# Two-half pipelining of the layer norms and the expert stage in `project_and_experts`

A Trainium2 kernel in raw Bass, reviewed for correctness before it was run.

## The reference

~~~python
import numpy as np
import jax
import jax.numpy as jnp
def _softmax(x, axis=-1):
    return jax.nn.softmax(x, axis=axis)
def _gelu(x):
    return jax.nn.gelu(x, approximate=True)
def _silu(x):
    return jax.nn.silu(x)
def _sigmoid(x):
    return jax.nn.sigmoid(x)
def _layernorm(x, axis=-1, eps=1e-05):
    m = jnp.mean(x, axis=axis, keepdims=True)
    v = jnp.var(x, axis=axis, keepdims=True)
    return (x - m) / jnp.sqrt(v + eps)
def _scatter_add(tgt, idx, src, axis=0):
    return tgt.at[idx].add(src)
def _segment_sum(src, seg, n):
    return jax.ops.segment_sum(src, seg, n)
kernel_name = 'mk_decoder_postln_d1_seqx_r8_240588'
def setup_inputs(seed: int=0):
    np.random.seed(seed)
    _w = jnp.asarray
    def _rec_inputs():
        import jax
        import jax.numpy as jnp
        _rk = jax.random.key(seed)
        x = -0.000125 + 0.9999 * jax.random.normal(jax.random.fold_in(_rk, 1), (4, 256, 256), jnp.float32)
        _lenS = 256 - jax.random.randint(jax.random.fold_in(_rk, 7), (4,), 0, max(1, 256 // 4) + 1, jnp.int32)
        _lenS2 = 256 - jax.random.randint(jax.random.fold_in(_rk, 8), (4,), 0, max(1, 256 // 4) + 1, jnp.int32)
        itok_BxS_13_99985 = jax.random.randint(jax.random.fold_in(_rk, 11), (4, 256), 13, 99986, jnp.int32)
        _ctx_2048P = jax.random.normal(jax.random.fold_in(_rk, 12), (4, 16, 256), jnp.float32)
        _ctx_2048c = jax.random.dirichlet(jax.random.fold_in(_rk, 512), 0.3 * jnp.ones((16,), jnp.float32), (4, 256))
        _ctx_2048t = jnp.einsum('bsk,bkd->bsd', _ctx_2048c, _ctx_2048P)
        _ctx_2048t = _ctx_2048t * jax.lax.rsqrt(jnp.mean(jnp.square(_ctx_2048t)) + 1e-12) * 0.953939
        ctx_2048 = 6.82029e-06 + 0.0200006 * (_ctx_2048t + 0.3 * jax.random.normal(jax.random.fold_in(_rk, 612), (4, 256, 256), jnp.float32))
        return (x, itok_BxS_13_99985, ctx_2048)
    x, itok_BxS_13_99985, ctx_2048 = _rec_inputs()
    def _L0_attn_setup():
        import jax, jax.numpy as jnp
        import numpy as np
        HIDDEN = 256
        HEADS = 16
        HEAD_DIM = HIDDEN // HEADS
        SCALE = 1.0 / np.sqrt(HEAD_DIM).astype(np.float32)
        key = jax.random.key(seed)
        k1, k2, k3, k4, k5 = jax.random.split(key, 5)
        B, QL = (8, 128)
        NB, BS = (32, 128)
        query = jax.random.normal(k1, (B, QL, HIDDEN), dtype=jnp.float32)
        kv_k = jax.random.normal(k2, (NB, BS, HIDDEN), dtype=jnp.float32)
        kv_v = jax.random.normal(k3, (NB, BS, HIDDEN), dtype=jnp.float32)
        Wq = jax.random.normal(k4, (HIDDEN, HIDDEN), dtype=jnp.float32) * (1.0 / np.sqrt(HIDDEN))
        Wo = jax.random.normal(k5, (HIDDEN, HIDDEN), dtype=jnp.float32) * (1.0 / np.sqrt(HIDDEN))
        return {'query': query, 'kv_k': kv_k, 'kv_v': kv_v, 'Wq': Wq, 'Wo': Wo}
    _L0_attn_all = _L0_attn_setup()
    _L0_attn_in = {k: v for k, v in _L0_attn_all.items() if k in ('kv_k', 'kv_v', 'Wq', 'Wo')}
    del _L0_attn_all
    def _L0_xattn_setup():
        import jax, jax.numpy as jnp
        import numpy as np
        B, S, D = (4, 512, 256)
        E = 4
        F = 1024 // E
        VOCAB = 12500
        key = jax.random.key(seed)
        k1, k2, k3, k4, k5 = jax.random.split(key, 5)
        hidden_states = jax.random.normal(k1, (B, S, D), dtype=jnp.float32)
        token_ids = jax.random.randint(k2, (B, S), 0, VOCAB, dtype=jnp.int64)
        Wg = jax.random.normal(k3, (E, F, D), dtype=jnp.float32) * 0.02
        Wu = jax.random.normal(k4, (E, F, D), dtype=jnp.float32) * 0.02
        Wd = jax.random.normal(k5, (E, D, F), dtype=jnp.float32) * 0.02
        return {'hidden_states': hidden_states, 'token_ids': token_ids, 'Wg': Wg, 'Wu': Wu, 'Wd': Wd}
    _L0_xattn_all = _L0_xattn_setup()
    _L0_xattn_in = {k: v for k, v in _L0_xattn_all.items() if k in ()}
    del _L0_xattn_all
    def _L0_ffn_setup():
        import jax, jax.numpy as jnp
        import numpy as np
        HIDDEN = 256
        FFN = 176
        N_EXPERTS = 64
        TOP_K = 6
        N_SHARED = 2
        SHARED_FFN = FFN * N_SHARED
        ROUTED_SCALING = 1.0
        EPS = 1e-20
        def _moe_forward(x, gate_w, w_gate_up, w_down, ws_gate_up, ws_down):
            T = x.shape[0]
            logits = jnp.einsum('th,eh->te', x.astype(jnp.float32), gate_w.astype(jnp.float32))
            scores = jax.nn.softmax(logits, axis=-1)
            topk_w, topk_ids = jax.lax.top_k(scores, TOP_K)
            topk_w = topk_w / (jnp.sum(topk_w, axis=-1, keepdims=True) + EPS)
            topk_w = topk_w * ROUTED_SCALING
            comb = jnp.zeros((T, N_EXPERTS), dtype=x.dtype)
            comb = comb.at[jnp.arange(T)[:, None], topk_ids].add(topk_w.astype(x.dtype))
            gu = jnp.einsum('th,efh->tef', x, w_gate_up)
            g, u = (gu[..., :FFN], gu[..., FFN:])
            act = jax.nn.silu(g) * u
            act = act * comb[:, :, None]
            routed = jnp.einsum('tef,ehf->th', act, w_down)
            sgu = jnp.einsum('th,fh->tf', x, ws_gate_up)
            sg, su = (sgu[..., :SHARED_FFN], sgu[..., SHARED_FFN:])
            shared = jnp.einsum('tf,hf->th', jax.nn.silu(sg) * su, ws_down)
            return routed + shared
        key = jax.random.key(seed)
        k0, k1, k2, k3, k4, k5 = jax.random.split(key, 6)
        hidden_states = jax.random.normal(k0, (1, 32, HIDDEN), dtype=jnp.float32)
        gate_w = jax.random.normal(k1, (N_EXPERTS, HIDDEN), dtype=jnp.float32) * 0.05
        w_gate_up = jax.random.normal(k2, (N_EXPERTS, 2 * FFN, HIDDEN), dtype=jnp.float32) * 0.02
        w_down = jax.random.normal(k3, (N_EXPERTS, HIDDEN, FFN), dtype=jnp.float32) * 0.02
        ws_gate_up = jax.random.normal(k4, (2 * SHARED_FFN, HIDDEN), dtype=jnp.float32) * 0.02
        ws_down = jax.random.normal(k5, (HIDDEN, SHARED_FFN), dtype=jnp.float32) * 0.02
        return {'hidden_states': hidden_states, 'gate_w': gate_w, 'w_gate_up': w_gate_up, 'w_down': w_down, 'ws_gate_up': ws_gate_up, 'ws_down': ws_down}
    _L0_ffn_all = _L0_ffn_setup()
    _L0_ffn_in = {k: v for k, v in _L0_ffn_all.items() if k in ('gate_w', 'w_gate_up', 'w_down', 'ws_gate_up', 'ws_down')}
    del _L0_ffn_all
    return {'x': x, 'itok_BxS_13_99985': itok_BxS_13_99985, 'ctx_2048': ctx_2048, 'L0_attn_kv_k': _L0_attn_in['kv_k'], 'L0_attn_kv_v': _L0_attn_in['kv_v'], 'L0_attn_Wq': _L0_attn_in['Wq'], 'L0_attn_Wo': _L0_attn_in['Wo'], 'L0_ffn_gate_w': _L0_ffn_in['gate_w'], 'L0_ffn_w_gate_up': _L0_ffn_in['w_gate_up'], 'L0_ffn_w_down': _L0_ffn_in['w_down'], 'L0_ffn_ws_gate_up': _L0_ffn_in['ws_gate_up'], 'L0_ffn_ws_down': _L0_ffn_in['ws_down']}
def reference(x, itok_BxS_13_99985, ctx_2048, L0_attn_kv_k, L0_attn_kv_v, L0_attn_Wq, L0_attn_Wo, L0_ffn_gate_w, L0_ffn_w_gate_up, L0_ffn_w_down, L0_ffn_ws_gate_up, L0_ffn_ws_down):
    import jax
    import jax.numpy as jnp
    def _L0_attn_ref(query, kv_k, kv_v, Wq, Wo):
        import jax, jax.numpy as jnp
        import numpy as np
        HIDDEN = 256
        HEADS = 16
        HEAD_DIM = HIDDEN // HEADS
        SCALE = 1.0 / np.sqrt(HEAD_DIM).astype(np.float32)
        B, QL, _ = query.shape
        NB, BS, _ = kv_k.shape
        KV = NB * BS
        Q = (query @ Wq.T).reshape(B, QL, HEADS, HEAD_DIM)
        K = kv_k.reshape(KV, HEADS, HEAD_DIM)
        V = kv_v.reshape(KV, HEADS, HEAD_DIM)
        scores = jnp.einsum('bqhd,khd->bhqk', Q, K) * SCALE
        attn = jax.nn.softmax(scores, axis=-1)
        out = jnp.einsum('bhqk,khd->bqhd', attn, V).reshape(B, QL, HIDDEN)
        return out @ Wo.T
    def _L0_xattn_ref(hidden_states, token_ids, Wg, Wu, Wd):
        import jax, jax.numpy as jnp
        import numpy as np
        B, S, D = (4, 512, 256)
        E = 4
        F = 1024 // E
        VOCAB = 12500
        tokens_per_expert = VOCAB // E
        tid = jnp.clip(token_ids, 0, VOCAB - 1)
        expert_ids = jnp.minimum(tid // tokens_per_expert, E - 1)
        out = jnp.zeros_like(hidden_states)
        for e in range(E):
            g = jax.nn.silu(jnp.einsum('bsd,fd->bsf', hidden_states, Wg[e]))
            u = jnp.einsum('bsd,fd->bsf', hidden_states, Wu[e])
            y = jnp.einsum('bsf,df->bsd', g * u, Wd[e])
            out = jnp.where((expert_ids == e)[..., None], y, out)
        return out
    def _L0_ffn_ref(hidden_states, gate_w, w_gate_up, w_down, ws_gate_up, ws_down):
        import jax, jax.numpy as jnp
        import numpy as np
        HIDDEN = 256
        FFN = 176
        N_EXPERTS = 64
        TOP_K = 6
        N_SHARED = 2
        SHARED_FFN = FFN * N_SHARED
        ROUTED_SCALING = 1.0
        EPS = 1e-20
        def _moe_forward(x, gate_w, w_gate_up, w_down, ws_gate_up, ws_down):
            T = x.shape[0]
            logits = jnp.einsum('th,eh->te', x.astype(jnp.float32), gate_w.astype(jnp.float32))
            scores = jax.nn.softmax(logits, axis=-1)
            topk_w, topk_ids = jax.lax.top_k(scores, TOP_K)
            topk_w = topk_w / (jnp.sum(topk_w, axis=-1, keepdims=True) + EPS)
            topk_w = topk_w * ROUTED_SCALING
            comb = jnp.zeros((T, N_EXPERTS), dtype=x.dtype)
            comb = comb.at[jnp.arange(T)[:, None], topk_ids].add(topk_w.astype(x.dtype))
            gu = jnp.einsum('th,efh->tef', x, w_gate_up)
            g, u = (gu[..., :FFN], gu[..., FFN:])
            act = jax.nn.silu(g) * u
            act = act * comb[:, :, None]
            routed = jnp.einsum('tef,ehf->th', act, w_down)
            sgu = jnp.einsum('th,fh->tf', x, ws_gate_up)
            sg, su = (sgu[..., :SHARED_FFN], sgu[..., SHARED_FFN:])
            shared = jnp.einsum('tf,hf->th', jax.nn.silu(sg) * su, ws_down)
            return routed + shared
        B, S, H = hidden_states.shape
        x = hidden_states.reshape(-1, H)
        out = _moe_forward(x, gate_w, w_gate_up, w_down, ws_gate_up, ws_down)
        return out.reshape(B, S, H)
    x = _layernorm(x + _L0_attn_ref(x, L0_attn_kv_k, L0_attn_kv_v, L0_attn_Wq, L0_attn_Wo), axis=-1)
    x = _layernorm(x + _L0_xattn_ref(x, itok_BxS_13_99985, ctx_2048, ctx_2048, ctx_2048), axis=-1)
    x = _layernorm(x + _L0_ffn_ref(x, L0_ffn_gate_w, L0_ffn_w_gate_up, L0_ffn_w_down, L0_ffn_ws_gate_up, L0_ffn_ws_down), axis=-1)
    return x
_drawn_inputs = setup_inputs
def setup_inputs(seed=0):
    import zlib
    import numpy as np
    out = dict(_drawn_inputs(seed))
    spreads = {}
    factors = {'L0_ffn_gate_w': 8.0,
     'L0_ffn_w_gate_up': 8.0,
     'L0_ffn_w_down': 8.0,
     'L0_ffn_ws_gate_up': 2.846,
     'L0_ffn_ws_down': 2.839}
    for name, (base, spread) in spreads.items():
        noise = np.random.default_rng([zlib.crc32(name.encode()), seed]).standard_normal(out[name].shape)
        drawn = base * np.exp(spread * noise) if base else spread * noise
        out[name] = jnp.asarray(drawn.astype(out[name].dtype))
    for name, factor in factors.items():
        out[name] = (out[name] * factor).astype(out[name].dtype)
    return out
~~~

## The kernel before

This version passed the check below.

Parts that the change does not touch are left out, as marked.

~~~python
import numpy as np
import concourse.bass as bass
from concourse import mybir
from contextlib import ExitStack
F32 = mybir.dt.float32
BF16 = mybir.dt.bfloat16
I32 = mybir.dt.int32
U32 = mybir.dt.uint32
ALU = mybir.AluOpType
ACT = mybir.ActivationFunctionType
AX = mybir.AxisListType
P = 128
T, D = 1024, 256
DC = D // P
QT = T // P
HEADS, HD = 16, 16
KV = 4096
KT = KV // P
SCALE = 1.0 / 4.0
EPS = 1e-5
GROUPS = [(0, 0), (0, 1), (0, 2), (1, 0), (1, 1), (2, 0)]
RUNS = [(0, 3), (1, 2), (2, 1)]
ROWS = len(GROUPS) * HD
MROWS = 3
RING = 4
AHEAD = 3
HALF = 512
PAIRS = QT * KV // 1024
FIRST_PAIRS = 6
STEPS = 2 * KT
ROWS_AT = (STEPS - 4, STEPS - 1)
STARTED = 3
SLOTS = 4
SG = STEPS // 4
CHS = [1024, 512]
E1 = 4
F1 = 256
VOCAB = 12500
def attention(nc, ctx, a, oT, keep):
    sb = lambda name, shape, dt: ctx.enter_context(nc.sbuf_tensor(name, shape, dt))
    pb = lambda name, shape: ctx.enter_context(nc.psum_tensor(name, shape, F32))
    sem = lambda name: ctx.enter_context(nc.semaphore(name))
# ... lines 43 to 82 left out
    kparts = nc.dram_tensor("kparts", [3, D, KV], BF16, kind="Internal").ap()
    qparts = nc.dram_tensor("qparts", [3, D, T], BF16, kind="Internal").ap()
# ... lines 85 to 113 left out
    LOADED = 2 * len(RUNS) * 16
    NCHS = [KV // ch for ch in CHS]
    UNITS = [("k", 0), ("k", 1), ("q", 0), ("q", 1)] + [("k", i) for i in range(2, NCHS[0])] + [("q", 2), ("q", 3)]
# ... lines 117 to 121 left out
    TURNS = [(0, 0)] + [turn for u in range(len(UNITS)) for turn in ((u + 1, 0), (u, 1)) if turn[0] < len(UNITS)]
    nth_turn = {turn: n + 1 for n, turn in enumerate(TURNS)}
    RING_OF = [(kind, k) for n in range(STEPS)
               for kind, k in [("row", half) for half in range(2) if ROWS_AT[half] == n] + [("block", n)]]
    def bank(kind, k):
        return RING_OF.index((kind, k)) % 3
    LAST_BANKS = [Sb[:, n, :] for n in range(3)] + [Mb[:, n // 2, n % 2 * HALF:(n % 2 + 1) * HALF] for n in range(4)]
# ... lines 129 to 231 left out
    def _(pool):
        order = [0]
        def link(ins):
            order[0] += 1
            ins.then_inc(s_kpo, 1)
            pool.wait_ge(s_kpo, order[0])
        def select(m, compare, base=0, pattern=None, fill=1.0):
            link(nc.gpsimd.affine_select(out=m, in_=m, compare_op=compare, fill=fill, base=base,
                                         pattern=pattern or [[-1, m.shape[1]]], channel_multiplier=1))
# ... lines 241 to 257 left out
        pool.wait_ge(s_zero, 1)
        def pad_v(h, b, nth, waits):
            pool.wait_ge(s_vload[b], 16 * nth)
            if waits:
                pool.wait_ge(s_pv, SLOTS + (h - 1) * SG)
                pool.wait_ge(s_v, h)
            nc.gpsimd.tensor_tensor(vpad[b][:, :, 0:HD], vstage[b][:, :, :],
                                    zero[:, :].rearrange("p (k d) -> p k d", k=KT), ALU.add).then_inc(s_v, 1)
        pad_v(0, 0, 1, False)
        pool.wait_ge(s_v, 1)
# ... lines 268 to 282 left out
        for i in range(NCHS[1]):
# ... lines 284 to 289 left out
            link(nc.gpsimd.tensor_copy(part[:, 1, :], res[:, :]))
            nc.gpsimd.tensor_tensor(part[:, 2, :], res[:, :], part[:, 1, :], ALU.subtract).then_inc(s_kp, 1)
            pool.wait_ge(s_kp, i + 1)
        for h in range(2, RING):
# ... lines 294 to 298 left out
    def _(act):
# ... lines 300 to 312 left out
        def move_rows(h, b, half):
            act.wait_ge(s_mt, 2 * h + half + 1)
            nc.scalar.activation(qstack[b][ROWS:ROWS + MROWS, half * HALF:(half + 1) * HALF],
                                 Sb[ROWS:ROWS + MROWS, bank("row", half), :], ACT.Copy).then_inc(s_qm, 1)
        def exps(h, first, end, last=False):
            for n in range(first, end):
# ... lines 319 to 350 left out
    def _(dve):
        nc.vector.memset(zero[:, :], 0.0).then_inc(s_zero, 1)
        for u, second in TURNS:
            src, res, part = unit(u)
            if second:
                dve.wait_ge(s_hm, nth_turn[u, 1])
                dve.wait_ge(s_rl, nth_turn[u, 0])
                nc.vector.tensor_tensor(part[2], res[:, :], part[1], ALU.subtract).then_inc(s_rl, 1)
            else:
                dve.wait_ge(s_hm, nth_turn[u, 0])
                if u >= 2:
                    dve.wait_ge(s_rl, nth_turn[u - 2, 1])
                nc.vector.tensor_tensor(res[:, :], src[:, :], part[0], ALU.subtract).then_inc(s_rl, 1)
        def link(ins, count):
            ins.then_inc(s_mch, 1)
            dve.wait_ge(s_mch, count)
        CHAIN = 3
# ... lines 368 to 377 left out
        def low_part(h):
            dve.wait_ge(s_mid, h + 1)
            nc.vector.tensor_tensor(m3[:, :, 2], mres2[:, :], m3[:, :, 1], ALU.subtract).then_inc(s_m3, 1)
        def maxima(h, first, chain):
            for j in range(PAIRS):
# ... lines 383 to 402 left out
    def _(pe):
# ... lines 404 to 410 left out
        def pair(h, b, j, u, first):
# ... lines 412 to 417 left out
            last = nc.tensor.matmul(Mb[:, j % 2, u * HALF:(u + 1) * HALF], qstack[b][0:ROWS, qt * P:(qt + 1) * P],
                                    kstack[b][0:ROWS, k0:k0 + HALF], start=True, stop=True)
            if u == 1:
                last.then_inc(s_mx, 1)
        def max_rows(h, half):
            for qt in range(4):
                last = nc.tensor.matmul(Sb[ROWS:ROWS + MROWS, bank("row", half), qt * P:(qt + 1) * P], m3[:, 4 * half + qt, :],
                                        ident[:, :], start=True, stop=True)
            last.then_inc(s_mt, 1)
        def weigh(h, b, g):
# ... lines 428 to 433 left out
            for c in range(4):
                last = nc.tensor.matmul(Ob[32 * c:32 * c + 32, :], vpad[b % 2][:, 4 * s + c, :],
                                        weights[:, g % SLOTS, c, :], start=(s == 0), stop=(s == SG // 2 - 1),
                                        skip_group_check=True)
            last.then_inc(s_pv, 1)
        def steps(h, b, nth, left, first, end):
            for n in range(first, end):
                half, kt = n // KT, n % KT
# ... lines 442 to 456 left out
                nc.tensor.matmul(block_bank(n, left < 1), kstack[b][:, kt * P:(kt + 1) * P],
                                 qstack[b][:, half * HALF:(half + 1) * HALF], start=True, stop=True
                                 ).then_inc(s_st, 1)
                j = n // 2 + FIRST_PAIRS
                if j < PAIRS and left >= 1:
                    pair(h + 1, (b + 1) % RING, j, n % 2, False)
                elif left >= 2:
                    if j == PAIRS and n % 2 == 0:
                        stacked(b + 2, nth)
                    pair(h + 2, (b + 2) % RING, j - PAIRS, n % 2, False)
                if left >= 1 and n >= 5 and n % 4 == 1:
                    weigh(h, b, n // 4 - 1)
                if left < 1 and n >= 8 and n % 4 == 0:
                    weigh(h, b, n // 4 - 2)
        def stacked(b, nth):
            pe.wait_ge(s_stack[b % RING], LOADED * (nth + b // RING - (b % RING == 0)))
        def head(h, b, nth, left):
            steps(h, b, nth, left, STARTED, STEPS)
            if left >= 1:
                b1, nth1 = (b + 1) % RING, nth + (b + 1) // RING
                steps(h + 1, b1, nth1, left - 1, 0, STARTED - 1)
                weigh(h, b, SG - 1)
# ... lines 479 to 483 left out
        for j in range(PAIRS):
            for u in range(2):
                pair(0, 0, j, u, True)
        pe.wait_ge(s_rl, len(TURNS))
        pe.wait_ge(s_const, 1)
# ... lines 489 to 502 left out
            head(h, h % RING, h // RING + 1, min(2, HEADS - 1 - h))
def project_and_experts(nc, ctx, oT, keep):
    sb = lambda name, shape, dt: ctx.enter_context(nc.sbuf_tensor(name, shape, dt))
    sem = lambda name: ctx.enter_context(nc.semaphore(name))
    banks = [ctx.enter_context(nc.psum_tensor(f"bank{i}", [P, 2, HALF], F32)) for i in range(4)]
    x, woT, ctxT, mask, ident = (keep[n] for n in ("x", "woT", "ctxT", "mask", "ident"))
    den = sb("den", [P, 4, P], F32)
    rden = sb("rden", [P, P], F32)
    rres = sb("rres", [P, P], F32)
    rpart = sb("rpart", [P, 3, P], BF16)
    rrow = sb("rrow", [3 * HEADS, T], BF16)
    att = sb("att", [P, DC, T], F32)
    stats = sb("stats", [P, QT, 6], F32)
    mv = sb("mv", [P, QT, 2], F32)
    var = sb("var", [P, QT], F32)
    std = sb("std", [P, QT], F32)
    rstd = sb("rstd", [P, QT], F32)
    x1 = sb("x1", [P, QT, D], F32)
    x1T = sb("x1T", [P, DC, T], F32)
    silu = sb("silu", [P, 2, HALF], F32)
    hid = oT[:, 0:E1 * 2, :].rearrange("p (e f) t -> p e f t", f=2)
    xm = oT[:, E1 * 2:E1 * 4, :].rearrange("p (e c) t -> p e c t", c=DC)
    s_den = sem("s_den")
    s_rden = sem("s_rden")
    s_rrow = sem("s_rrow")
    s_u = sem("s_u")
    s_uc = sem("s_uc")
    s_r = sem("s_r")
    s_dch = sem("s_dch")
    s_att = sem("s_att")
    s_proj = sem("s_proj")
    s_sum = sem("s_sum")
    s_var = sem("s_var")
    s_std = sem("s_std")
    s_x1 = sem("s_x1")
    s_tr = sem("s_tr")
    s_x1T = sem("s_x1T")
    s_xm = [sem("s_xmd"), sem("s_xmp")]
    s_z = sem("s_z")
    s_si = sem("s_si")
    s_h = sem("s_h")
    s_y = sem("s_y")
    s_x2 = sem("s_x2")
    block = ctx.enter_context(nc.Block())
    SPREAD = T // P
    def order_of_z():
        for e in range(E1):
            for half in range(2):
                for f in range(2):
                    yield e, half, f
    @block.sync
    def _(sp):
        for g in range(4):
            sp.dma_start(den[:, g, :], oT[32 * g + HD:32 * g + HD + 1, :, :]).then_inc(s_den, 16)
        sp.wait_ge(s_rden, 1)
        for part in range(3):
            sp.dma_start(rrow[part * HEADS:(part + 1) * HEADS, :].rearrange("h (c t) -> h c t", c=SPREAD),
                         rpart[:, part, :]).then_inc(s_rrow, 16)
    @block.gpsimd
    def _(pool):
        for qt in range(QT):
            pool.wait_ge(s_x1T, qt + 1)
            t = slice(qt * P, (qt + 1) * P)
            for e in (2, 3):
                m = mask[:, e, t].rearrange("p (o t) -> p o t", o=1).broadcast_to([P, DC, P])
                nc.gpsimd.tensor_tensor(xm[:, e, :, t], x1T[:, :, t], m, ALU.mult).then_inc(s_xm[1], 1)
                pool.wait_ge(s_xm[1], 2 * qt + e - 1)
    @block.scalar
    def _(act):
        for c in range(DC):
            act.wait_ge(s_u, c + 1)
            nc.scalar.activation(att[:, c, :], banks[c][:, :, :].rearrange("p a n -> p (a n)"), ACT.Copy
                                 ).then_inc(s_uc, 1)
        def root(nth):
            act.wait_ge(s_var, nth)
            nc.scalar.activation(std[:, :], var[:, :], ACT.Sqrt).then_inc(s_std, 1)
        root(1)
        for qt in range(QT):
            act.wait_ge(s_tr, qt + 1)
            nc.scalar.activation(x1T[:, :, qt * P:(qt + 1) * P], banks[2 + qt % 2][:, 0, 0:D]
                                 .rearrange("p (c n) -> p c n", c=DC), ACT.Copy).then_inc(s_x1T, 1)
        for n in range(4 * E1):
            act.wait_ge(s_z, n + 1)
            if n >= 2:
                act.wait_ge(s_h, n - 1)
            nc.scalar.activation(silu[:, n % 2, :], banks[n % 4][:, 0, :], ACT.Silu).then_inc(s_si, 1)
        root(2)
    @block.vector
    def _(dve):
        order = [0]
        def link(ins):
            order[0] += 1
            ins.then_inc(s_dch, 1)
            dve.wait_ge(s_dch, order[0])
        dve.wait_ge(s_den, 64)
        link(nc.vector.tensor_tensor(den[:, 0:2, :], den[:, 0:2, :], den[:, 2:4, :], ALU.add))
        link(nc.vector.tensor_tensor(den[:, 0, :], den[:, 0, :], den[:, 1, :], ALU.add))
        link(nc.vector.reciprocal(rden[:, :], den[:, 0, :]))
        link(nc.vector.tensor_copy(rpart[:, 0, :], rden[:, :]))
        link(nc.vector.tensor_tensor(rres[:, :], rden[:, :], rpart[:, 0, :], ALU.subtract))
        link(nc.vector.tensor_copy(rpart[:, 1, :], rres[:, :]))
        nc.vector.tensor_tensor(rpart[:, 2, :], rres[:, :], rpart[:, 1, :], ALU.subtract).then_inc(s_rden, 1)
        dve.wait_ge(s_uc, DC)
        for n in range(2 * DC):
            half, c = n // DC, n % DC
            t = slice(half * HALF, (half + 1) * HALF)
            dve.wait_ge(s_r, n + 1)
            nc.vector.tensor_tensor(att[:, c, t], banks[2 + c][:, half, :], att[:, c, t], ALU.mult
                                    ).then_inc(s_att, 1)
        def statistics(nth, qt, bank, base):
            nc.vector.tensor_tensor(base, bank, base, ALU.add).then_inc(s_sum, 1)
            dve.wait_ge(s_sum, nth)
            link(nc.vector.bn_stats(stats[:, qt, :], base))
            link(nc.vector.bn_aggr(mv[:, qt, :], stats[:, qt, :]))
        def deviations(nth):
            nc.vector.tensor_scalar(var[:, :], mv[:, :, 1], EPS, None, ALU.add).then_inc(s_var, 1)
            dve.wait_ge(s_std, nth)
            link(nc.vector.reciprocal(rstd[:, :], std[:, :]))
        def normalise(qt, out, base, done):
            nc.vector.tensor_scalar(out, base, mv[:, qt, 0:1], rstd[:, qt:qt + 1], ALU.subtract,
                                    ALU.mult).then_inc(done, 1)
        for qt in range(QT):
            dve.wait_ge(s_proj, qt + 1)
            statistics(qt + 1, qt, banks[qt % 2][:, 0, 0:D], x[:, qt, :])
        deviations(1)
        for qt in range(QT):
            normalise(qt, x1[:, qt, :], x[:, qt, :], s_x1)
        for qt in range(QT):
            dve.wait_ge(s_x1T, qt + 1)
            t = slice(qt * P, (qt + 1) * P)
            for e in (0, 1):
                m = mask[:, e, t].rearrange("p (o t) -> p o t", o=1).broadcast_to([P, DC, P])
                nc.vector.tensor_tensor(xm[:, e, :, t], x1T[:, :, t], m, ALU.mult).then_inc(s_xm[0], 1)
        for n, (e, half, f) in enumerate(order_of_z()):
            dve.wait_ge(s_si, n + 1)
            nc.vector.tensor_tensor(hid[:, e, f, half * HALF:(half + 1) * HALF], banks[n % 4][:, 0, :],
                                    silu[:, n % 2, :], ALU.mult).then_inc(s_h, 1)
        dve.wait_ge(s_x1, QT)
        for qt in range(QT):
            dve.wait_ge(s_y, qt + 1)
            statistics(QT + qt + 1, qt, banks[qt % 2][:, 0, 0:D], x1[:, qt, :])
        deviations(2)
        for qt in range(QT):
            normalise(qt, x[:, qt, :], x1[:, qt, :], s_x2)
    @block.tensor
    def _(pe):
        for c in range(DC):
            for half in range(2):
                for j in range(2):
                    for q in range(4):
                        last = nc.tensor.matmul(banks[c][32 * q:32 * q + 32, half, :], keep["pick"][:, j, :],
                                                oT[:, 8 * c + 2 * q + j, half * HALF:(half + 1) * HALF],
                                                start=(j == 0), stop=(j == 1), skip_group_check=True)
            last.then_inc(s_u, 1)
        pe.wait_ge(s_rrow, 3 * 16)
        for n in range(2 * DC):
            half, c = n // DC, n % DC
            nc.tensor.matmul(banks[2 + c][:, half, :], keep["spread"][:, 8 * c:8 * c + 8, :]
                             .rearrange("h q m -> h (q m)"), rrow[:, half * HALF:(half + 1) * HALF],
                             start=True, stop=True).then_inc(s_r, 1)
        for qt in range(QT):
            if qt % (QT // 2) == 0:
                pe.wait_ge(s_att, DC * (qt // (QT // 2) + 1))
            if qt >= 2:
                pe.wait_ge(s_sum, qt - 1)
            for c in range(DC):
                last = nc.tensor.matmul(banks[qt % 2][:, 0, 0:D], att[:, c, qt * P:(qt + 1) * P], woT[:, c, :],
                                        start=(c == 0), stop=(c == DC - 1))
            last.then_inc(s_proj, 1)
        for qt in range(QT):
            pe.wait_ge(s_x1, qt + 1)
            if qt >= 2:
                pe.wait_ge(s_x1T, qt - 1)
            for c in range(DC):
                last = nc.tensor.transpose(banks[2 + qt % 2][:, 0, c * P:(c + 1) * P], x1[:, qt, c * P:(c + 1) * P],
                                           ident)
            last.then_inc(s_tr, 1)
        pe.wait_ge(s_x1T, QT)
        for n, (e, half, f) in enumerate(order_of_z()):
            pe.wait_ge(s_xm[e // 2], QT * (half + 1))
            if n >= 4:
                pe.wait_ge(s_h, n - 3)
            for c in range(DC):
                last = nc.tensor.matmul(banks[n % 4][:, 0, :], ctxT[:, e, c, f * P:(f + 1) * P],
                                        xm[:, e, c, half * HALF:(half + 1) * HALF], start=(c == 0), stop=(c == DC - 1))
            last.then_inc(s_z, 1)
        pe.wait_ge(s_h, 4 * E1)
        for qt in range(QT):
            if qt >= 2:
                pe.wait_ge(s_sum, QT + qt - 1)
            for e in range(E1):
                for f in range(2):
                    last = nc.tensor.matmul(banks[qt % 2][:, 0, 0:D], hid[:, e, f, qt * P:(qt + 1) * P],
                                            ctxT[:, e, f, :], start=(e == 0 and f == 0), stop=(e == E1 - 1 and f == 1))
            last.then_inc(s_y, 1)
NE, FFN, TOPK = 64, 176, 6
FC = FFN // 2
SF = 2 * FFN
SFC = SF // FC
UNROLL = 4
TILES = -(-((T * TOPK + NE * (P - 1)) // P) // UNROLL) * UNROLL
ALL = TILES + UNROLL
PICKS = QT * TOPK
ROW = D + NE
FP16 = mybir.dt.float16
def mixture(nc, ctx, a, keep, out):
    sb = lambda name, shape, dt: ctx.enter_context(nc.sbuf_tensor(name, shape, dt))
    pb = lambda name, shape: ctx.enter_context(nc.psum_tensor(name, shape, F32))
    sem = lambda name: ctx.enter_context(nc.semaphore(name))
    x2, gateT, swgu, swd, ident, iota, before, upto, onesb, onesf = (keep[n] for n in (
        "x", "gateT", "swgu", "swd", "ident", "iota", "before", "upto", "onesb", "onesf"))
    iota16 = sb("iota16", [P, P], FP16)
    token = sb("token", [P, QT], F32)
    spare = sb("spare", [P, 1], F32)
    zero = sb("zero3", [P, D], F32)
    x2T = sb("x2T", [P, DC, T], F32)
    logits = sb("logits", [P, QT, NE], F32)
    red = sb("red", [P, 4, QT], F32)
    scores = sb("scores", [P, QT, NE], F32)
    top = sb("top", [P, QT, 8], F32)
    topi = sb("topi", [P, QT, 8], U32)
    topf = sb("topf", [P, QT, 8], F32)
    chosen = sb("chosen", [P, TOPK, QT, NE], F32)
    place = sb("place", [P, TOPK, QT, NE], F32)
    anyj = sb("anyj", [P, QT, NE], BF16)
    picked = sb("picked", [P, QT, NE], F32)
    weight = sb("weight", [P, QT, NE], F32)
    filled = sb("filled", [P, NE], I32)
    tilesi = sb("tilesi", [P, NE], I32)
    tiles = sb("tiles", [P, NE], F32)
    ends = sb("ends", [P, NE], F32)
    base = sb("base", [P, NE], F32)
    where = sb("where", [P, QT, NE], F32)
    slotf = sb("slotf", [P, PICKS], F32)
# ... lines 737 to 770 left out
    acc2 = sb("acc2", [P, QT, D], F32)
    stats = sb("stats3", [P, QT, 6], F32)
    mv = sb("mv3", [P, QT, 2], F32)
    var = sb("var3", [P, QT], F32)
    std = sb("std3", [P, QT], F32)
    rstd = sb("rstd3", [P, QT], F32)
    shift = sb("shift", [P, QT // 2], F32)
    A = [pb(f"A{b}", [P, HALF]) for b in range(2)]
    G = [pb(f"G{b}", [P, HALF]) for b in range(2)]
    H = [pb(f"H{b}", [P, HALF]) for b in range(2)]
    Y = [pb(f"Y{b}", [P, HALF]) for b in range(2)]
    count_row, count_col, end_col = A[1][:, 0:NE], A[1][0:NE, NE:NE + 1], A[1][0:NE, NE + 1:NE + 2]
    owner_all, found_at = A[1][:, P:P + ALL], A[1][:, 2 * P:2 * P + ALL]
    SHARED = [(G[0], G[1]), (H[1], A[0])]
    rows = nc.dram_tensor("rows", [T, ROW], F32, kind="Internal").ap()
    sums = [nc.dram_tensor(f"sums{b}", [T + P, D], F32, kind="Internal").ap() for b in range(2)]
    by_tile = lambda m: m.rearrange("(q p) d -> p q d", p=P)
    s_po = sem("m_po")
    s_pc = sem("m_pc")
# ... lines 790 to 813 left out
    s_acc = sem("m_acc")
    s_sum = sem("m_sum")
    s_src = sem("m_src")
    s_dst = sem("m_dst")
# ... lines 818 to 822 left out
    s_si = sem("m_si")
    s_h = sem("m_h")
    s_th = sem("m_th")
    s_hT = sem("m_hT")
# ... lines 827 to 834 left out
    s_pa = sem("m_pa")
    s_var = sem("m_var")
    s_std = sem("m_std")
    s_shift = sem("m_shift")
# ... lines 839 to 841 left out
    ROUNDS = TILES // UNROLL
    LEAST = T * TOPK // P // UNROLL
    HT = QT // 2
    SPAN = 4
# ... lines 846 to 870 left out
    def _(sp):
        sp.dma_start(by_tile(rows[:, 0:D]), x2).then_inc(s_xd, 16)
        sp.dma_start(by_tile(sums[1][0:T, :]), x2).then_inc(s_sum, 16)
        sp.wait_ge(s_pc, 1)
        for b in range(2):
            sp.dma_start(sums[b][T:T + P, :], zero[:, :]).then_inc(s_sum, 16)
        sp.wait_ge(s_wt, 1)
        sp.dma_start(by_tile(rows[:, D:ROW]), weight[:, :, :]).then_inc(s_xd, 16)
# ... lines 879 to 885 left out
        sp.wait_ge(s_acc, QT)
        sp.dma_start(by_tile(sums[0][0:T, :]), acc[:, :, :]).then_inc(s_sum, 16)
        def step(n, r):
            sp.wait_ge(s_dn, n + 1)
# ... lines 890 to 904 left out
        for b in range(2):
            q = slice(b * HT, (b + 1) * HT)
            sp.wait_ge(s_y[b], HT)
            sp.dma_start(out[:, q, :], acc[:, q, :]).then_inc(s_out, 16)
        sp.wait_ge(s_out, 32)
    @block.gpsimd
    def _(pool):
        order = [0]
        def link(ins):
            order[0] += 1
            ins.then_inc(s_po, 1)
            pool.wait_ge(s_po, order[0])
        link(nc.gpsimd.iota(iota16[:, :], [[1, P]], base=0, channel_multiplier=0, allow_small_or_imprecise_dtypes=True))
        link(nc.gpsimd.iota(token[:, :], [[P, QT]], base=1, channel_multiplier=1, allow_small_or_imprecise_dtypes=True))
# ... lines 919 to 921 left out
        def shared(qt):
            b = qt % 2
            pool.wait_ge(s_ss, 2 * (qt + 1))
            if qt >= 2:
                pool.wait_ge(s_st, qt - 1)
            nc.gpsimd.tensor_tensor(shid[b][:, :], ssilu[b][:, :], sup[b][:, :], ALU.mult).then_inc(s_sh, 1)
            pool.wait_ge(s_sh, qt + 1)
        for qt in range(3):
# ... lines 930 to 932 left out
        nc.gpsimd.tensor_tensor(weight[:, :, :], picked[:, :, :], red[:, 3, :].rearrange("p (q o) -> p q o", o=1)
                                .broadcast_to([P, QT, NE]), ALU.mult).then_inc(s_wt, 1)
        pool.wait_ge(s_wt, 1)
        for qt in range(3, QT - 1):
# ... lines 937 to 941 left out
        for r in range(UNROLL):
            pool.wait_ge(s_src, r + 1)
            gather(r)
            if r == 1:
                shared(QT - 1)
        pool.wait_ge(s_sum, 64)
        def step(n, r):
            pool.wait_ge(s_tx, n + 1)
# ... lines 950 to 957 left out
            nc.gpsimd.indirect_dma_start(sums[r % 2], bass.IndirectOffsetOnAxis(ap=dst[r][:, :], axis=0), yt[r][:, :], None,
                                         compute_op=ALU.add).then_inc(s_add[r % 2], 16)
        steps(pool, step)
        for b in range(2):
            pool.wait_ge(s_back[b], 32)
            for qt in range(b * HT + HT // 2, (b + 1) * HT):
                nc.gpsimd.tensor_tensor(acc[:, qt, :], acc[:, qt, :], acc2[:, qt, :], ALU.add).then_inc(s_pa, 1)
                pool.wait_ge(s_pa, qt - HT // 2 * (b + 1) + 1)
    @block.scalar
    def _(act):
# ... lines 968 to 1020 left out
        for b in range(2):
            h = slice(b * HT, (b + 1) * HT)
            act.wait_ge(s_var, b + 1)
            nc.scalar.activation(std[:, h], var[:, h], ACT.Sqrt).then_inc(s_std, 1)
            if b == 0:
                act.wait_ge(s_shift, 1)
                for qt in range(HT):
                    nc.scalar.activation(acc[:, qt, :], acc[:, qt, :], ACT.Identity, scale=rstd[:, qt:qt + 1],
                                         bias=shift[:, qt:qt + 1]).then_inc(s_y[0], 1)
    @block.vector
    def _(dve):
        order = [0]
        def link(ins, wait=True):
            order[0] += 1
            ins.then_inc(s_ch, 1)
            if wait:
                dve.wait_ge(s_ch, order[0])
        spread = lambda v: v.rearrange("p (q o) -> p q o", o=1).broadcast_to([P, QT, NE])
        dve.wait_ge(s_lg, 1)
        lg = Y[1][:, :].rearrange("p (q e) -> p q e", e=NE)
        link(nc.vector.tensor_reduce(red[:, 0, :], lg, AX.X, ALU.max))
        nc.vector.tensor_tensor(logits[:, :, :], lg, spread(red[:, 0, :]), ALU.subtract).then_inc(s_sub, 1)
        dve.wait_ge(s_ex, 1)
        link(nc.vector.tensor_reduce(red[:, 1, :], scores[:, :, :], AX.X, ALU.add))
        link(nc.vector.reciprocal(red[:, 2, :], red[:, 1, :]))
        link(nc.vector.tensor_tensor(scores[:, :, :], scores[:, :, :], spread(red[:, 2, :]), ALU.mult))
        for qt in range(QT):
            link(nc.vector.max(top[:, qt, :], scores[:, qt, :]), wait=(qt == QT - 1))
        for qt in range(QT):
            link(nc.vector.max_index(topi[:, qt, :], top[:, qt, :], scores[:, qt, :]), wait=(qt == QT - 1))
        link(nc.vector.tensor_copy(topf[:, :, :], topi[:, :, :]))
        experts = iota[:, 0:NE].rearrange("p (o e) -> p o e", o=1).broadcast_to([P, QT, NE])
        for j in range(TOPK):
            link(nc.vector.tensor_tensor(chosen[:, j, :, :], experts, spread(topf[:, :, j]), ALU.is_equal),
                 wait=(j == TOPK - 1))
        nc.vector.tensor_reduce(anyj[:, :, :], chosen[:, :, :, :].rearrange("p j q e -> p (q e) j"), AX.X,
                                ALU.max).then_inc(s_any, 1)
        link(nc.vector.tensor_reduce(red[:, 0, :], top[:, :, 0:TOPK], AX.X, ALU.add))
        link(nc.vector.tensor_scalar(red[:, 1, :], red[:, 0, :], 1e-20, None, ALU.add))
        nc.vector.reciprocal(red[:, 3, :], red[:, 1, :]).then_inc(s_any, 1)
        dve.wait_ge(s_rank, 1)
        link(nc.vector.tensor_scalar(filled[:, :], count_row, float(P - 1), None, ALU.add), wait=False)
        link(nc.vector.tensor_scalar(cfill[:, 0:1], count_col, float(P - 1), None, ALU.add))
        link(nc.vector.tensor_scalar(cfill[:, 1:2], cfill[:, 0:1], 7, None, ALU.logical_shift_right))
# ... lines 1065 to 1072 left out
        for j in range(TOPK):
            link(nc.vector.tensor_tensor(place[:, j, :, :], chosen[:, j, :, :], where[:, :, :], ALU.mult),
                 wait=False)
        link(nc.vector.tensor_scalar(rounds[0:1, 0:1], ends[0:1, NE - 1:NE], float(UNROLL - 1), None, ALU.add))
        nc.vector.tensor_scalar(rounds[0:1, 1:2], rounds[0:1, 0:1], 2, None, ALU.logical_shift_right).then_inc(s_row, 1)
        dve.wait_ge(s_ce, 1)
        link(nc.vector.tensor_copy(cend[:, :], end_col))
        nc.vector.tensor_scalar(past[:, :], iota[0:NE, 0:ALL], cend[:, 0:1], None, ALU.is_ge).then_inc(s_past, 1)
        link(nc.vector.tensor_reduce(slotf[:, :], place[:, :, :, :].rearrange("p j q e -> p (j q) e"), AX.X, ALU.add))
        link(nc.vector.tensor_copy(sloti[:, 0, :], slotf[:, :]))
        link(nc.vector.tensor_scalar(sloti[:, 1, :], sloti[:, 0, :], P - 1, None, ALU.bitwise_and), wait=False)
        link(nc.vector.tensor_scalar(sloti[:, 2, :], sloti[:, 0, :], 7, None, ALU.logical_shift_right))
        link(nc.vector.tensor_copy(rowf[:, :], sloti[:, 1, :]), wait=False)
        link(nc.vector.tensor_copy(tilef[:, :], sloti[:, 2, :]))
        dve.wait_ge(s_ow, 1)
        nc.vector.tensor_scalar(owner[:, :], owner_all[0:1, :], float(NE - 1), None, ALU.min).then_inc(s_row, 1)
        link(nc.vector.tensor_scalar(ownerf[:, :], owner_all, float(NE - 1), None, ALU.min), wait=False)
        dve.wait_ge(s_pc, 1)
        for n in range(PICKS):
# ... lines 1092 to 1096 left out
            nc.vector.tensor_scalar(is_tile[:, n, :], iota16[:, 0:ALL], tilef[:, n:n + 1], token[:, n % QT:n % QT + 1],
                                    ALU.is_equal, ALU.mult).then_inc(s_oh, 1)
        dve.wait_ge(s_fd, PICKS)
        link(nc.vector.tensor_copy(found[:, :], found_at))
        link(nc.vector.tensor_scalar(source[:, :], found[:, :], -1.0, 0.0, ALU.add, ALU.max), wait=False)
        link(nc.vector.tensor_scalar(empty[:, :], found[:, :], 0.0, spare[:, 0:1], ALU.is_equal, ALU.mult))
        nc.vector.scalar_tensor_tensor(out=target[:, :], in0=found[:, :], scalar=-1.0, in1=empty[:, :], op0=ALU.add,
                                       op1=ALU.add).then_inc(s_idx, 1)
        def multiply(n, b):
            dve.wait_ge(s_si, n + 1)
            after(dve, s_th, n - 1, n, 2)
            nc.vector.tensor_tensor(hid[b][:, :], G[b][:, FFN:2 * FFN], silu[b][:, :], ALU.mult).then_inc(s_h, 1)
        multiply(0, 0)
        def step(n, r):
# ... lines 1111 to 1116 left out
            nc.vector.scalar_tensor_tensor(out=wsel[b][:, :], in0=iota[:, 0:NE], scalar=ownerf[:, bass.ds(n, 1)],
                                           in1=xg[r][:, D:ROW], op0=ALU.is_equal, op1=ALU.mult).then_inc(s_ws, 1)
            multiply(n + 1, (r + 1) % 2)
            dve.wait_ge(s_ws, n + 1)
            nc.vector.tensor_reduce(wcol[b][:, :], wsel[b][:, :], AX.X, ALU.add).then_inc(s_wc, 1)
            dve.wait_ge(s_wc, n + 1)
            dve.wait_ge(s_dn, n + 1)
            after(dve, s_add[r % 2], added(n, r), n, UNROLL)
            nc.vector.tensor_scalar(yt[r][:, :], Y[b][:, 0:D], wcol[b][:, 0:1], None, ALU.mult).then_inc(s_yc, 1)
        steps(dve, step)
        def sums_of(b):
            dve.wait_ge(s_back[b], 32)
            first = b * HT
            for qt in range(first, first + HT // 2):
                link(nc.vector.tensor_tensor(acc[:, qt, :], acc[:, qt, :], acc2[:, qt, :], ALU.add),
                     wait=(qt == first + HT // 2 - 1))
            for qt in range(first, first + HT):
                if qt == first + HT // 2:
                    dve.wait_ge(s_pa, (b + 1) * HT // 2)
                link(nc.vector.bn_stats(stats[:, qt, :], acc[:, qt, :]), wait=(qt == first + HT - 1))
            for qt in range(first, first + HT):
                link(nc.vector.bn_aggr(mv[:, qt, :], stats[:, qt, :]), wait=(qt == first + HT - 1))
            nc.vector.tensor_scalar(var[:, first:first + HT], mv[:, first:first + HT, 1], EPS, None, ALU.add
                                    ).then_inc(s_var, 1)
        def deviations(b):
            h = slice(b * HT, (b + 1) * HT)
            dve.wait_ge(s_std, b + 1)
            link(nc.vector.reciprocal(rstd[:, h], std[:, h]))
        sums_of(0)
        deviations(0)
        link(nc.vector.tensor_tensor(shift[:, :], mv[:, 0:HT, 0], rstd[:, 0:HT], ALU.mult))
        nc.vector.tensor_scalar(shift[:, :], shift[:, :], -1.0, None, ALU.mult).then_inc(s_shift, 1)
        sums_of(1)
        deviations(1)
        for qt in range(HT, QT):
            nc.vector.tensor_scalar(acc[:, qt, :], acc[:, qt, :], mv[:, qt, 0:1], rstd[:, qt:qt + 1], ALU.subtract,
                                    ALU.mult).then_inc(s_y[1], 1)
    @block.tensor
    def _(pe):
# ... lines 1156 to 1205 left out
        SOUGHT = {4: (0, 1), 5: (1, 3), 6: (3, TOPK)}
        for qt in range(QT):
# ... lines 1208 to 1211 left out
            if qt == 2:
                pe.wait_ge(s_ct, 1)
                nc.tensor.matmul(end_col, upto, ctilef[:, :], start=True, stop=True).then_inc(s_ce, 1)
            shared_rest(qt)
            if qt == 1:
                ranks()
            if qt == 2:
                pe.wait_ge(s_past, 1)
                nc.tensor.matmul(owner_all, onesb[0:NE, :], past[:, :], start=True, stop=True).then_inc(s_ow, 1)
            for n in range(*(QT * j for j in SOUGHT.get(qt, (0, 0)))):
                find(n)
# ... lines 1223 to 1241 left out
        def step(n, r):
            b = r % 2
            pe.wait_ge(s_h, n + 1)
            after(pe, s_hT, n - 1, n, 2)
            for f in range(2):
# ... lines 1247 to 1258 left out
def program(nc, a, out):
    with ExitStack() as whole:
        def kept(name, shape, dt=F32):
            t = whole.enter_context(nc.sbuf_tensor(name, shape, dt))
            return t[tuple(slice(None) for _ in shape)]
        keep = {
# ... lines 1265 to 1279 left out
            "s_ld": whole.enter_context(nc.semaphore("s_ld")),
        }
        with nc.sbuf_tensor("oT", [P, HEADS, T], F32) as oT:
# ... lines 1283 to 1288 left out
def kernel(x, itok_BxS_13_99985, ctx_2048, L0_attn_kv_k, L0_attn_kv_v, L0_attn_Wq, L0_attn_Wo, L0_ffn_gate_w,
# ... lines 1290 to 1314 left out
    a = {n: nc.dram_tensor(n + "_in", v.shape, mybir.dt.from_np(v.dtype), kind="ExternalInput").ap()
         for n, v in arrays.items()}
    out = nc.dram_tensor("out", (P, QT, D), F32, kind="ExternalOutput").ap()
# ... lines 1318 to 1321 left out
~~~

## The change

The change splits each of the two layer norms in `project_and_experts` into two halves of four token tiles, so that the square root, the reciprocal and the normalisation of the first half can run while the second half is still being projected. The `bn_stats` and `bn_aggr` chains now wait once per half instead of once per instruction. The expert products are produced half by half, with all experts of one token half first. TensorE's wait before the down projection of the first four tiles then asks only for that half's eight hidden blocks, instead of all sixteen.

~~~diff
--- before.py
+++ after.py
@@ -544,11 +544,12 @@
     s_y = sem("s_y")
     s_x2 = sem("s_x2")
     block = ctx.enter_context(nc.Block())
     SPREAD = T // P
+    HT = QT // 2
     def order_of_z():
-        for e in range(E1):
-            for half in range(2):
+        for half in range(2):
+            for e in range(E1):
                 for f in range(2):
                     yield e, half, f
     @block.sync
     def _(sp):
@@ -572,12 +573,14 @@
         for c in range(DC):
             act.wait_ge(s_u, c + 1)
             nc.scalar.activation(att[:, c, :], banks[c][:, :, :].rearrange("p a n -> p (a n)"), ACT.Copy
                                  ).then_inc(s_uc, 1)
-        def root(nth):
-            act.wait_ge(s_var, nth)
-            nc.scalar.activation(std[:, :], var[:, :], ACT.Sqrt).then_inc(s_std, 1)
-        root(1)
+        def root(nth, half):
+            h = slice(half * HT, (half + 1) * HT)
+            act.wait_ge(s_var, 2 * nth + half + 1)
+            nc.scalar.activation(std[:, h], var[:, h], ACT.Sqrt).then_inc(s_std, 1)
+        for half in range(2):
+            root(0, half)
         for qt in range(QT):
             act.wait_ge(s_tr, qt + 1)
             nc.scalar.activation(x1T[:, :, qt * P:(qt + 1) * P], banks[2 + qt % 2][:, 0, 0:D]
                                  .rearrange("p (c n) -> p c n", c=DC), ACT.Copy).then_inc(s_x1T, 1)
@@ -585,16 +588,18 @@
             act.wait_ge(s_z, n + 1)
             if n >= 2:
                 act.wait_ge(s_h, n - 1)
             nc.scalar.activation(silu[:, n % 2, :], banks[n % 4][:, 0, :], ACT.Silu).then_inc(s_si, 1)
-        root(2)
+        for half in range(2):
+            root(1, half)
     @block.vector
     def _(dve):
         order = [0]
-        def link(ins):
+        def link(ins, wait=True):
             order[0] += 1
             ins.then_inc(s_dch, 1)
-            dve.wait_ge(s_dch, order[0])
+            if wait:
+                dve.wait_ge(s_dch, order[0])
         dve.wait_ge(s_den, 64)
         link(nc.vector.tensor_tensor(den[:, 0:2, :], den[:, 0:2, :], den[:, 2:4, :], ALU.add))
         link(nc.vector.tensor_tensor(den[:, 0, :], den[:, 0, :], den[:, 1, :], ALU.add))
         link(nc.vector.reciprocal(rden[:, :], den[:, 0, :]))
@@ -608,26 +613,26 @@
             t = slice(half * HALF, (half + 1) * HALF)
             dve.wait_ge(s_r, n + 1)
             nc.vector.tensor_tensor(att[:, c, t], banks[2 + c][:, half, :], att[:, c, t], ALU.mult
                                     ).then_inc(s_att, 1)
-        def statistics(nth, qt, bank, base):
-            nc.vector.tensor_tensor(base, bank, base, ALU.add).then_inc(s_sum, 1)
-            dve.wait_ge(s_sum, nth)
-            link(nc.vector.bn_stats(stats[:, qt, :], base))
-            link(nc.vector.bn_aggr(mv[:, qt, :], stats[:, qt, :]))
-        def deviations(nth):
-            nc.vector.tensor_scalar(var[:, :], mv[:, :, 1], EPS, None, ALU.add).then_inc(s_var, 1)
-            dve.wait_ge(s_std, nth)
-            link(nc.vector.reciprocal(rstd[:, :], std[:, :]))
-        def normalise(qt, out, base, done):
-            nc.vector.tensor_scalar(out, base, mv[:, qt, 0:1], rstd[:, qt:qt + 1], ALU.subtract,
-                                    ALU.mult).then_inc(done, 1)
-        for qt in range(QT):
-            dve.wait_ge(s_proj, qt + 1)
-            statistics(qt + 1, qt, banks[qt % 2][:, 0, 0:D], x[:, qt, :])
-        deviations(1)
-        for qt in range(QT):
-            normalise(qt, x1[:, qt, :], x[:, qt, :], s_x1)
+        def norm(nth, ready, bank_of, base, out, done):
+            for half in range(2):
+                tiles = range(half * HT, (half + 1) * HT)
+                h = slice(half * HT, (half + 1) * HT)
+                for qt in tiles:
+                    dve.wait_ge(ready, qt + 1)
+                    nc.vector.tensor_tensor(base[:, qt, :], bank_of(qt), base[:, qt, :], ALU.add).then_inc(s_sum, 1)
+                    dve.wait_ge(s_sum, nth * QT + qt + 1)
+                    link(nc.vector.bn_stats(stats[:, qt, :], base[:, qt, :]), wait=(qt == tiles[-1]))
+                for qt in tiles:
+                    link(nc.vector.bn_aggr(mv[:, qt, :], stats[:, qt, :]), wait=(qt == tiles[-1]))
+                nc.vector.tensor_scalar(var[:, h], mv[:, h, 1], EPS, None, ALU.add).then_inc(s_var, 1)
+                dve.wait_ge(s_std, 2 * nth + half + 1)
+                link(nc.vector.reciprocal(rstd[:, h], std[:, h]))
+                for qt in tiles:
+                    nc.vector.tensor_scalar(out[:, qt, :], base[:, qt, :], mv[:, qt, 0:1], rstd[:, qt:qt + 1],
+                                            ALU.subtract, ALU.mult).then_inc(done, 1)
+        norm(0, s_proj, lambda qt: banks[qt % 2][:, 0, 0:D], x, x1, s_x1)
         for qt in range(QT):
             dve.wait_ge(s_x1T, qt + 1)
             t = slice(qt * P, (qt + 1) * P)
             for e in (0, 1):
@@ -637,14 +642,9 @@
             dve.wait_ge(s_si, n + 1)
             nc.vector.tensor_tensor(hid[:, e, f, half * HALF:(half + 1) * HALF], banks[n % 4][:, 0, :],
                                     silu[:, n % 2, :], ALU.mult).then_inc(s_h, 1)
         dve.wait_ge(s_x1, QT)
-        for qt in range(QT):
-            dve.wait_ge(s_y, qt + 1)
-            statistics(QT + qt + 1, qt, banks[qt % 2][:, 0, 0:D], x1[:, qt, :])
-        deviations(2)
-        for qt in range(QT):
-            normalise(qt, x[:, qt, :], x1[:, qt, :], s_x2)
+        norm(1, s_y, lambda qt: banks[qt % 2][:, 0, 0:D], x1, x, s_x2)
     @block.tensor
     def _(pe):
         for c in range(DC):
             for half in range(2):
@@ -685,10 +685,11 @@
             for c in range(DC):
                 last = nc.tensor.matmul(banks[n % 4][:, 0, :], ctxT[:, e, c, f * P:(f + 1) * P],
                                         xm[:, e, c, half * HALF:(half + 1) * HALF], start=(c == 0), stop=(c == DC - 1))
             last.then_inc(s_z, 1)
-        pe.wait_ge(s_h, 4 * E1)
         for qt in range(QT):
+            if qt % HT == 0:
+                pe.wait_ge(s_h, 2 * E1 * (qt // HT + 1))
             if qt >= 2:
                 pe.wait_ge(s_sum, QT + qt - 1)
             for e in range(E1):
                 for f in range(2):
~~~

## The check

The check is the build for the chip, then a run in the instruction-level simulator with its race detector on. The run must end, and the outputs must be finite and agree with the reference within bounds. The ways it can end:

A. it passes
B. a data race: two accesses to the same memory (SBUF, PSUM or DRAM) that nothing orders, a PSUM bank conflict among them
C. a semaphore race: a wait that different increments can meet, or an increment or clear that is not ordered with a wait and can change what the wait sees
D. deadlock or hang: instructions wait on each other for ever, whether the build finds the cycle, the simulator stops, or the run times out
E. NaN or inf turns up in an output or on the way
F. wrong values: finite, but they differ from the reference by more than the check allows
G. a read of memory that was never written or still holds another tile's data, or an access out of bounds
H. the build refuses the kernel: no space, an operand or instruction that the hardware rules do not allow, or a check of the builder such as low-precision accumulation
I. the chip stops the program with an error

## The review, before the run

**PSUM `banks[0]` and `banks[1]`, from the z loop to the y loop (highest risk).**
- The z loop writes `banks[n % 4][:, 0, :]` for n = 0..15. ScalarE reads that block for the silu, and VectorE reads it again for the `hid` product, which increments `s_h`.
- The last users are n=12 in bank 0, n=13 in bank 1, n=14 in bank 2 and n=15 in bank 3.
- The y loop then writes `banks[qt % 2][:, 0, 0:D]`, so y(0) overwrites columns of z(12) and y(1) overwrites columns of z(13).
- The old `pe.wait_ge(s_h, 4 * E1)` required 16 and covered both reuse of the banks and readiness of `hid`. The new wait is `2 * E1 * (qt // HT + 1)`, which is 8 at qt=0 and 16 only at qt=4.
- The strongest earlier wait on TensorE is `pe.wait_ge(s_h, n - 3)` at n=15, which gives `s_h >= 12`. That proves the products n=0..11 finished.
- y(0) needs 13 and y(1) needs 14. Nothing else supplies them, because the `s_sum` wait starts at qt=2.
- ScalarE's silu(12) is not covered either, since `s_h >= 12` only implies silu(11).
- So the start=True matmul of y(0) is unordered with two reads of z(12), and y(1) likewise with z(13). This is a write after read on the same bytes and also the same bank, where the Trainium skill's PSUM page says engines must be kept apart by semaphores.
- Timing may be benign, because z(13) to z(15) stand between z(12) and y(0) on TensorE. No semaphore guarantees it.

**Readiness of `hid`.** With half outermost, n=0..7 are exactly the eight (e, f) blocks of half 0. So 8 is the right count for the data of qt 0..3, and 16 for qt 4..7. The count is right for the operand but not for the destination.

**`xm`.** Each of `s_xm[0]` and `s_xm[1]` gets two increments per tile, 8 per half. `QT * (half + 1)` is 8 then 16, which is correct under the new order.

**`silu`.** It has two slots, and ScalarE waits `s_h >= n - 1` before reusing one. This is safe.

**`s_var` and `s_std`.** There are four increments each. Both sides wait for `2 * nth + half + 1`, which is 1, 2, 3, 4. This is safe.

**`s_sum`.** `nth * QT + qt + 1` runs 1..16. TensorE's waits of `qt - 1` and `QT + qt - 1` still match.

**`s_dch` with `wait=False`.** The last instruction of each chain waits for the total count, so every `bn_stats` is done before `bn_aggr`, and every `bn_aggr` before `var`. All increments come from VectorE.

**`var`, `std`, `rstd`, `mv`, `stats` reused in the second norm.** VectorE waits `s_std` after ScalarE reads `var`. The reciprocal is waited through `link` before a later `s_var` releases ScalarE. `dve.wait_ge(s_x1, QT)` closes the earlier reads of `mv`, `rstd` and `x`. This is safe.

**Deadlock.** VectorE's first half needs only `s_proj` up to 4. TensorE can project through qt=5 on the first half's four sums, and continues as half 1 runs. ScalarE's second root needs `s_var` 2, which depends on projections issued before any transpose. In the second norm, half 0 needs y(0..3), which do not depend on half 1. There is no cycle.

**Shapes and numerics.** The slices `[:, h]` are four columns wide, `mv[:, h, 1]` matches `var[:, h]`, and the arithmetic is the same per tile. There are no new buffers or dtypes.

The place that deserves the least trust is the wait guarding the first two down-projection tiles. A race detector that follows semaphore values should report TensorE's write to `banks[0]` against ScalarE's or VectorE's read of z(12).

Chances: A 0.08, B 0.85, C 0.02, D 0.01, E 0.005, F 0.025, G 0.005, H 0.003, I 0.002.

Forecast: B.

## The result

The version failed with a data race.

~~~text
PsumBankConflict: PSUM bank conflict (core 0): Activation READ(bank0) and the earlier PE WRITE(bank0) both use PSUM bank 0, partitions 0-31, and nothing orders them: the earlier instruction is PE instruction #3312 and engine Activation is only synchronized with PE instructions through #3302. Two engines may not access one 2048-byte PSUM bank within the same 32-partition quadrant at the same time, reads included and whether or not their bytes overlap (here partitions 0-127 on PE and 0-127 on Activation): the bank is one single-ported RAM per partition and the hardware does not arbitrate. On trn2 the NEFF runs to completion and NRT reports TRAINIUM_NC_ERROR_TYPE_PSUM_COLLISION (NRT_EXEC_COMPLETED_WITH_ERR, code 1004), a colliding read can return corrupted data and a colliding Activation or DVE write is mostly dropped; measured for every pairing of a PE write, an Activation read or write and a DVE read or write in one block, clean across quadrants and across banks. Order the two with a semaphore wait, or put them on different banks. (neuron-cc's scheduler fences such pairs, in a pass concourse does not run; Tile serializes the accesses to each PSUM bank.)
Prior Instruction I-7530 :  PE Matmult out=[dt.float32@bank0_set:[[1024, 128], [1, 256]]] in=[dt.float32@ctxT_set+768:[[2048, 128], [1, 256]], dt.float32@oT_set+3072:[[16384, 128], [1, 128]]] start_tensor_calc=False stop_tensor_calc=False tile_size=(128, 128) tile_position=(0, 0) 
Current Instruction I-7156 : ACT Activation wait:S[s_h]>=11 out=[dt.float32@silu_set:[[1024, 128], [1, 512]]] in=[dt.float32@bank0_set:[[1024, 128], [1, 512]], 0, 1, 0] func=ActivationFunctionType.Silu  update:S[s_si]++1
~~~

## The repair

A later version passed the same check. Against the failing version:

~~~diff
--- before.py
+++ after.py
@@ -637,19 +637,19 @@
             t = slice(qt * P, (qt + 1) * P)
             for e in (0, 1):
                 m = mask[:, e, t].rearrange("p (o t) -> p o t", o=1).broadcast_to([P, DC, P])
                 nc.vector.tensor_tensor(xm[:, e, :, t], x1T[:, :, t], m, ALU.mult).then_inc(s_xm[0], 1)
         for n, (e, half, f) in enumerate(order_of_z()):
             dve.wait_ge(s_si, n + 1)
             nc.vector.tensor_tensor(hid[:, e, f, half * HALF:(half + 1) * HALF], banks[n % 4][:, 0, :],
                                     silu[:, n % 2, :], ALU.mult).then_inc(s_h, 1)
         dve.wait_ge(s_x1, QT)
-        norm(1, s_y, lambda qt: banks[qt % 2][:, 0, 0:D], x1, x, s_x2)
+        norm(1, s_y, lambda qt: banks[qt % 2][:, 1, 0:D], x1, x, s_x2)
     @block.tensor
     def _(pe):
         for c in range(DC):
             for half in range(2):
                 for j in range(2):
                     for q in range(4):
                         last = nc.tensor.matmul(banks[c][32 * q:32 * q + 32, half, :], keep["pick"][:, j, :],
                                                 oT[:, 8 * c + 2 * q + j, half * HALF:(half + 1) * HALF],
                                                 start=(j == 0), stop=(j == 1), skip_group_check=True)
@@ -687,19 +687,19 @@
                                         xm[:, e, c, half * HALF:(half + 1) * HALF], start=(c == 0), stop=(c == DC - 1))
             last.then_inc(s_z, 1)
         for qt in range(QT):
             if qt % HT == 0:
                 pe.wait_ge(s_h, 2 * E1 * (qt // HT + 1))
             if qt >= 2:
                 pe.wait_ge(s_sum, QT + qt - 1)
             for e in range(E1):
                 for f in range(2):
-                    last = nc.tensor.matmul(banks[qt % 2][:, 0, 0:D], hid[:, e, f, qt * P:(qt + 1) * P],
+                    last = nc.tensor.matmul(banks[qt % 2][:, 1, 0:D], hid[:, e, f, qt * P:(qt + 1) * P],
                                             ctxT[:, e, f, :], start=(e == 0 and f == 0), stop=(e == E1 - 1 and f == 1))
             last.then_inc(s_y, 1)
 NE, FFN, TOPK = 64, 176, 6
 FC = FFN // 2
 SF = 2 * FFN
 SFC = SF // FC
 UNROLL = 4
 TILES = -(-((T * TOPK + NE * (P - 1)) // P) // UNROLL) * UNROLL
 ALL = TILES + UNROLL
~~~

## Which parts matter

Each of these was run through the same check:

- only the part of the repair at lines 646 to 646 (from `norm(1, s_y, lambda qt: banks[qt % 2][:, 0, 0:D], x1, x, s_x2)`) of the failing version: failed with a data race, as before
- only the part of the repair at lines 696 to 696 (from `last = nc.tensor.matmul(banks[qt % 2][:, 0, 0:D], hid[:, e, f, qt * P:`) of the failing version: gave wrong values ("output 0 (4, 256, 256): relative error 2.422e-01 (under 2e-2 is asked for); farthest at (1, 110, 87): 1.1433762311935425 for -2.2037405967712402")

## Why

**The fault.** The change replaced `pe.wait_ge(s_h, 4 * E1)`, which was 16, with `pe.wait_ge(s_h, 2 * E1 * (qt // HT + 1))`. The new wait is 8 at qt=0 and 16 only at qt=4.

The old wait did two jobs. It said that all of `hid` was written, and it said that every reader of the z blocks in PSUM had finished. At qt=0 and qt=1 the new count keeps only the first job, for the half of `hid` that those tiles read.

**Who uses the bank.** The z loop writes `banks[n % 4][:, 0, :]` for n=0..15. ScalarE reads each block for the silu, then VectorE reads it for the product that increments `s_h`. The last block in `banks[0]` is n=12 and the last in `banks[1]` is n=13. The first down-projection tile, qt=0, writes `banks[0][:, 0, 0:D]` and qt=1 writes `banks[1][:, 0, 0:D]`.

**The arithmetic.** Overwriting block 12 safely needs `s_h >= 13`. Block 13 needs 14. TensorE's strongest earlier wait is `pe.wait_ge(s_h, n - 3)` at n=15, which gives 12, so the later wait for 8 adds nothing. Twelve products prove that silus 0..11 are done and say nothing about silu 12. The `s_sum` wait starts at qt=2 and is too late.

**The message.**
- The Activation carries `wait:S[s_h]>=11`. ScalarE waits for `n - 1`, so this is n=12, reading 512 columns of `bank0_set`.
- The matmul reads `ctxT_set+768` and `oT_set+3072`. In `hid`, 3072 is block 3 of 1024 columns at column 0, which is e=1, f=1, qt=0. It is the fourth of the eight matmuls of the first tile.
- The instruction numbers fit. If #3302 is the last matmul of z(12), six matmuls for z(13) to z(15) follow, and the fourth after those is #3312.

**What the repair does.** Each `banks[i]` is `[P, 2, HALF]` in fp32, so index 0 and index 1 of the middle dimension are separate 2 KiB PSUM banks. The change at line 696 moves the down projection to `banks[qt % 2][:, 1, 0:D]`. The z loop never touches those banks. Their earlier use is the `pick` product, which ScalarE copies to `att` before `s_uc`, and that chain reaches TensorE through `s_att`. The write therefore no longer meets the silu or the product. This is a cure, and the count of 8 then suffices because only `hid` needs it.

The change at line 646 makes the second `norm` read from the same place. The runs of parts agree:
- With line 646 alone, TensorE still writes the shared bank and the race stays.
- With line 696 alone, no race is reported, but `norm` adds columns of index 0. Those still hold z values, and the output is wrong by 2.422e-01.

Line 696 removes the race, and line 646 is needed for correct values.

**Not involved.** The half-wise `root`, the half-wise `norm` with its `wait=False` links, and the counts on `s_var`, `s_std` and `s_dch` remain unchanged in the passing version. Reordering `order_of_z` also stays. It is what makes 8 the right count for `hid`.

Waiting for 13 before qt=0 and 14 before qt=1 should also order the accesses, at the cost of some overlap (not run).

**Not settled.** The message reports one pair only. The pair on `banks[1]` and VectorE's product reading block 12 follow from the code and are not reported. The message does not say why the fourth matmul is named instead of the first, or how far the two accesses overlapped in time.

## On a chip

Harm is possible: the Trainium skill's PSUM page says a TensorE write and a ScalarE or VectorE read of one bank and quadrant at the same time raise `PSUM_COLLISION` with status 1004 and can return wrong data, and by the code a write that lands early also replaces z values not yet read. Whether the accesses would overlap on a chip depends on timing, which nothing shown measures.

## The review in hindsight

The review named the fault, the bank, the pair and the letter. The deciding step was comparing the destination of the down projection with the last users of the z banks: "That proves the products n=0..11 finished", against "y(0) needs 13 and y(1) needs 14". It also kept the two roles of the old wait apart: "The count is right for the operand but not for the destination."

One remark is looser than the code allows. "Timing may be benign, because z(13) to z(15) stand between z(12) and y(0)" counts all three blocks as margin. The wait for 12 sits at n=15, so after the last proven point only z(15)'s two matmuls come before y(0). VectorE's product 12 comes after product 11, which is the increment that takes `s_h` to 12. If TensorE is held at that wait, the real margin is one block. The review did not rest its forecast on that remark.

## What to carry to other kernels

When a wait is lowered so that a consumer can start earlier, list everything the old count guaranteed: the operands being ready, and also the readers of the destination being finished. Compute the new count for each separately, using the strongest earlier wait on the same engine. If the destination needs more than the operands do, moving the output to a PSUM bank whose own earlier accesses are already ordered before the write can keep the early start, but every reader of that output must move with it, or the race can turn into wrong values.
